# A change to a kernel

A Trainium2 kernel in Tile for eight cores. Each change is traced through the code before it is run; then its result is given, and at the end why.

## The inputs

From the reference program:

~~~python
kernel_name = 'mk_adj_preln_d2_adj_r2_16781a'
_drawn_inputs = setup_float32
def setup_float32(seed: int=0):
    np.random.seed(seed)
    _w = jnp.asarray
    def _rec_inputs():
        import jax
        import jax.numpy as jnp
        _gk = jax.random.key(0)
        x = -0.0002928 + 1 * jax.random.normal(jax.random.fold_in(_gk, 1), (4096, 256), jnp.float32)
        _a = jax.random.bernoulli(jax.random.fold_in(_gk, 2), 0.000976562, (4096, 4096))
        _af = _a.astype(jnp.float32)
        adj = _af
        return (x, adj)
    x, adj = _rec_inputs()
    def _L0_gnn_setup():
        import jax, jax.numpy as jnp
        import numpy as np
        N = 4096
        D_IN = 256
        D_OUT = 256
        NEG_BIG = -9000000000000000.0
        key = jax.random.key(0)
        kx, ka, kw, kb, kn, ke = jax.random.split(key, 6)
        x = jax.random.normal(kx, (N, D_IN), dtype=jnp.float32)
        adj = (jax.random.uniform(ka, (N, N)) > 0.9).astype(jnp.float32)
        stdv = 1.0 / np.sqrt(D_OUT)
        weight = jax.random.uniform(kw, (D_IN, D_OUT), minval=-stdv, maxval=stdv, dtype=jnp.float32)
        bias = jax.random.uniform(kb, (D_OUT,), minval=-stdv, maxval=stdv, dtype=jnp.float32)
        node_w = jax.random.uniform(kn, (D_IN, 1), minval=-1.0, maxval=1.0, dtype=jnp.float32)
        stdv_e = 1.0 / np.sqrt(D_IN)
        edge_w = jax.random.uniform(ke, (D_IN, D_IN), minval=-stdv_e, maxval=stdv_e, dtype=jnp.float32)
        return {'x': x, 'adj': adj, 'weight': weight, 'bias': bias, 'node_w': node_w, 'edge_w': edge_w}
    _L0_gnn_all = _L0_gnn_setup()
    _L0_gnn_in = {k: v for k, v in _L0_gnn_all.items() if k in ('weight', 'bias', 'node_w', 'edge_w')}
    del _L0_gnn_all
    def _L1_gnn_setup():
        import jax, jax.numpy as jnp
        import numpy as np
        N = 4096
        DIN = 256
        DOUT = 256
        key = jax.random.key(0)
        k1, k2, k3 = jax.random.split(key, 3)
        H_in = jax.random.normal(k1, (N, DIN), dtype=jnp.float32)
        u = jax.random.uniform(k2, (N, N), dtype=jnp.float32)
        upper = (u < 0.005).astype(jnp.float32)
        upper = jnp.triu(upper, k=1)
        A = upper + upper.T
        limit = np.sqrt(6.0 / (DIN + DOUT)).astype(np.float32)
        W = jax.random.uniform(k3, (DIN, DOUT), dtype=jnp.float32, minval=-limit, maxval=limit)
        return {'H_in': H_in, 'A': A, 'W': W}
    _L1_gnn_all = _L1_gnn_setup()
    _L1_gnn_in = {k: v for k, v in _L1_gnn_all.items() if k in ('W',)}
    del _L1_gnn_all
    return {'x': x, 'adj': adj, 'L0_gnn_weight': _L0_gnn_in['weight'], 'L0_gnn_bias': _L0_gnn_in['bias'], 'L0_gnn_node_w': _L0_gnn_in['node_w'], 'L0_gnn_edge_w': _L0_gnn_in['edge_w'], 'L1_gnn_W': _L1_gnn_in['W']}
def setup_float32(seed=0):
    import zlib
    import numpy as np
    out = dict(_drawn_inputs(seed))
    spreads = {}
    factors = {'L0_gnn_weight': 8.0, 'L0_gnn_node_w': 8.0, 'L0_gnn_edge_w': 8.0}
    for name, (base, spread) in spreads.items():
        noise = np.random.default_rng([zlib.crc32(name.encode()), seed]).standard_normal(out[name].shape)
        drawn = base * np.exp(spread * noise) if base else spread * noise
        out[name] = jnp.asarray(drawn.astype(out[name].dtype))
    for name, factor in factors.items():
        out[name] = (out[name] * factor).astype(out[name].dtype)
    return out
def setup_inputs():
    return {k: jnp.asarray(v).astype(jnp.bfloat16) for k, v in setup_float32(0).items()}
~~~

## The kernel

This version passes the check below.

~~~python
from contextlib import ExitStack
import concourse.bass as bass
from concourse import mybir
from concourse import masks
from concourse.libnrt import CoreAddress, get_dma_mask_from_physical
from concourse.replica_groups import logical_to_physical_core_id
F32 = mybir.dt.float32
BF = mybir.dt.bfloat16
ALU = mybir.AluOpType
ACT = mybir.ActivationFunctionType
AX = mybir.AxisListType
RG = [list(range(8))]
NEG = -9000000000000000.0
EPS = 1e-5
R8 = ("core_a", "core_b", "hbm")
def input_shard_spec():
    return {"adj": (R8, None), "x": (R8, None)}
def kernel(tc, ins, outs):
    with ExitStack() as es:
        _body(tc, ins, outs, es)
def _body(tc, ins, outs, es):
    nc = tc.nc
    adj, x = ins["adj"], ins["x"]
    W0, B0 = ins["L0_gnn_weight"], ins["L0_gnn_bias"]
    NW, EW, W1 = ins["L0_gnn_node_w"], ins["L0_gnn_edge_w"], ins["L1_gnn_W"]
    out = outs[0]
    V, S, T, G, SP = nc.vector, nc.scalar, nc.tensor, nc.gpsimd, nc.sync
    sb = es.enter_context(tc.sbuf_pool(name="sb", bufs=1))
    wk = es.enter_context(tc.sbuf_pool(name="wk", bufs=2))
    pse = es.enter_context(tc.psum_pool(name="pe", bufs=2))
    pst = es.enter_context(tc.psum_pool(name="pt", bufs=2))
    pso = es.enter_context(tc.psum_pool(name="po", bufs=1))
    psm = es.enter_context(tc.psum_pool(name="pm", bufs=1))
    es.enter_context(tc.manual_schedule())
    def sync_after(late, early, why):
        tc.add_manual_dep(late.ins, early.ins.name,
                          mybir.DependencyInfo(mybir.DependencyClass.Sync, mybir.DependencyReason.DATA), reason=why)
    xs = sb.tile([128, 4, 256], BF, name="xs")
    xv = x[:, :].rearrange("(t p) d -> p t d", p=128)
    SP.dma_start(out=xs[:, 0:1, :], in_=xv[:, 0:1, :])
    ew = sb.tile([128, 2, 256], BF, name="ew")
    SP.dma_start(out=xs[:, 1:2, :], in_=xv[:, 1:2, :])
    SP.dma_start(out=ew[:], in_=EW[:, :].rearrange("(a p) d -> p a d", p=128))
    SP.dma_start(out=xs[:, 2:4, :], in_=xv[:, 2:4, :])
    adjn = [sb.tile([128, 4096], BF, name=f"adjn{t}") for t in range(4)]
    SP.dma_start(out=adjn[0][:], in_=adj[0:128, :])
    nwb = sb.tile([128, 256], BF, name="nwb")
    bb = sb.tile([128, 256], BF, name="bb")
    w0 = sb.tile([128, 2, 256], BF, name="w0")
    w1 = sb.tile([128, 2, 256], BF, name="w1")
    SP.dma_start(out=nwb[:], in_=NW[:, 0:1].rearrange("d o -> o d").broadcast_to([128, 256]))
    nc.scalar.preload_act_table_set("natural_log_exp_and_others")
    ident = sb.tile([128, 128], BF, name="ident")
    masks.make_identity(nc, ident[:])
    identf = sb.tile([128, 128], F32, name="identf")
    V.tensor_copy(identf[:], ident[:])
    onesf = sb.tile([128, 128], F32, name="onesf")
    V.memset(onesf[:], 1.0)
    epst = sb.tile([128, 1], F32, name="epst")
    V.memset(epst[:], EPS)
    hT = [sb.tile([128, 8, 256], BF, name=f"hT{t}", tag=f"hT{t}") for t in range(4)]
    hN = [sb.tile([128, 8, 256], BF, name=f"hN{t}") for t in range(4)]
    la = sb.tile([128, 8, 4], F32, name="la")
    lg = sb.tile([128, 4], F32, name="lg")
    mv1 = sb.tile([128, 4, 2], F32, name="mv1")
    r1 = sb.tile([128, 4], F32, name="r1")
    b1 = sb.tile([128, 4], F32, name="b1")
    hb = sb.tile([128, 4, 256], BF, name="hb")
    hn = sb.tile([128, 4, 256], BF, name="hn")
    hTo = sb.tile([128, 4, 256], BF, name="hTo")
    qT = sb.tile([128, 2, 512], BF, name="qT")
    mm = sb.tile([128, 2, 256], BF, name="mm")
    et = sb.tile([128, 2, 256], BF, name="et")
    sts = {}
    def stats(t):
        sts[t] = wk.tile([128, 6], F32, name="st")
        V.bn_stats(sts[t][:], xs[:, t, :])
    def aggr(t):
        V.bn_aggr(mv1[:, t, :], sts[t][:])
    def rstd(a, b):
        S.activation(r1[:, a:b], mv1[:, a:b, 1], ACT.Ln, bias=epst[:])
        S.activation(r1[:, a:b], r1[:, a:b], ACT.Exp, scale=-0.5)
    def norm(t):
        V.scalar_tensor_tensor(b1[:, t:t + 1], mv1[:, t, 0:1], -1.0, r1[:, t:t + 1], ALU.mult, ALU.mult)
        V.tensor_scalar(hn[:, t, :], xs[:, t, :], r1[:, t:t + 1], b1[:, t:t + 1], ALU.mult, ALU.add)
    tps = {}
    def transp(t):
        tps[t] = pst.tile([128, 2, 128], BF, name="tp", tag="pt")
        for kh in range(2):
            T.transpose(tps[t][:, kh, :], hn[:, t, kh * 128:(kh + 1) * 128], ident[:])
    evs = {}
    def evac_h(t):
        src = tps[t][:].rearrange("p a b -> p (a b)")
        if t == 3:
            evs[t] = S.activation(hTo[:, t, :], src, ACT.Relu)
        else:
            evs[t] = V.tensor_scalar(hTo[:, t, :], src, 0.0, None, ALU.max)
    def relu_h(t):
        S.activation(hb[:, t, :], xs[:, t, :], ACT.Relu, bias=b1[:, t:t + 1], scale=r1[:, t:t + 1])
    qps = {}
    def q_mm(a, b):
        qp = psm.tile([128, 2, 128], F32, name="qp", tag="pm")
        n = (b - a) * 128
        for k2 in range(2):
            for kh in range(2):
                T.matmul(qp[:, k2, :n], lhsT=mm[:, kh, k2 * 128:(k2 + 1) * 128],
                         rhs=hTo[:, a:b, kh * 128:(kh + 1) * 128], start=(kh == 0), stop=(kh == 1))
        qps[a] = qp
    def q_ev(a, b):
        S.copy(qT[:, :, a * 128:b * 128], qps[a][:, :, :(b - a) * 128])
    cc0 = tc.collective(replica_groups=RG, shared_outs=[d[:] for d in hT + hN] + [la[:]], sems=9)
    cc = cc0.__enter__()
    waits = []
    def send(c, dst, src, sem):
        waits.append((dst, sem, c.remote_dma_broadcast_einops(dst[:], src, remote_sem=sem, repeat="R p f -> S p R f")))
    def settle(c):
        for dst, sem, inc in waits:
            c.wait_inc(sem, inc, acquire=[dst[:]])
        waits.clear()
    wz = sb.tile([128, 512], BF, name="wz")
    V.memset(wz[:], 0.0)
    warm = pse.tile([128, 2, 512], F32, name="warm", tag="e")
    for k in range(6):
        T.matmul(warm[:, k % 2, :], lhsT=wz[:, 0:128], rhs=wz[:], start=True, stop=True)
    stats(0)
    aggr(0)
    rstd(0, 1)
    stats(1)
    norm(0)
    transp(0)
    aggr(1)
    rstd(1, 2)
    stats(2)
    aggr(2)
    evac_h(0)
    send(cc, hT[0], hTo[:, 0, :], cc.sems[0])
    etp = pst.tile([128, 2, 2, 128], BF, name="etp", tag="pt")
    for kh in range(2):
        for nh in range(2):
            T.transpose(etp[:, nh, kh, :], ew[:, kh, nh * 128:(nh + 1) * 128], ident[:])
    S.copy(et[:], etp[:].rearrange("p a b c -> p a (b c)"))
    mp = pse.tile([128, 2, 256], F32, name="mp", tag="e")
    for kh in range(2):
        for nh in range(2):
            T.matmul(mp[:, kh, :], lhsT=et[:, nh, kh * 128:(kh + 1) * 128], rhs=et[:, nh, :], start=(nh == 0), stop=(nh == 1))
    norm(1)
    transp(1)
    stats(3)
    aggr(3)
    S.copy(mm[:], mp[:])
    rstd(2, 4)
    evac_h(1)
    send(cc, hT[1], hTo[:, 1, :], cc.sems[1])
    q_mm(0, 1)
    norm(2)
    transp(2)
    q_ev(0, 1)
    norm(3)
    evac_h(2)
    send(cc, hT[2], hTo[:, 2, :], cc.sems[2])
    def send_n(t, gate):
        send(cc, hN[t], hb[:, t, :], cc.sems[4 + t])
        sync_after(cc.last_trigger, gate, "hN order")
    jks = []
    def LOGIT(t):
        jk = wk.tile([128, 256], F32, name="jk", bufs=4)
        G.tensor_tensor(jk[:], hfs[t][:], nwb[:], ALU.mult)
        jks.append(jk)
    def LOGSUM(t):
        S.activation(jks[t][:], jks[t][:], ACT.Copy, accum_out=lg[:, t:t + 1])
    adjT = sb.tile([128, 32, 512], BF, name="adjT")
    x1 = sb.tile([128, 4, 256], F32, name="x1")
    gb = sb.tile([128, 4, 256], BF, name="gb")
    dinv = sb.tile([128, 4], F32, name="dinv")
    deg4 = sb.tile([128, 4, 4], F32, name="deg4")
    deg1 = sb.tile([128, 4], F32, name="deg1")
    na = sb.tile([128, 4], F32, name="na")
    gA = [sb.tile([128, 8, 256], BF, name=f"gA{t}") for t in range(4)]
    ngm = sb.tile([128, 1], F32, name="ngm")
    cms = [sb.tile([128, 4], F32, name=f"cm{t}") for t in range(4)]
    nmxs = [sb.tile([128, 1], F32, name=f"nmx{t}") for t in range(4)]
    pss = [sb.tile([128, 4], F32, name=f"ps{t}") for t in range(4)]
    scs = [sb.tile([128, 1], F32, name=f"sc{t}") for t in range(4)]
    xbs = [sb.tile([128, 256], F32, name=f"xb{t}") for t in range(4)]
    def pview(ap, c):
        return ap.rearrange("p (r t q) -> p t r q", r=8, t=4)[:, c]
    def r8(ap):
        return ap.rearrange("p (r q) -> p r q", r=8)
    nms, eps_, ems, pbs, pts, ptts, ops, ups = {}, {}, {}, {}, {}, {}, {}, {}
    def NM(n):
        t, c = divmod(n, 4)
        nms[n] = wk.tile([128, 1024], BF, name="nm", bufs=3)
        V.tensor_scalar(r8(nms[n][:]), pview(adjn[t][:], c), 0.0, NEG, ALU.is_le, ALU.mult)
    last_e = {}
    def E(n, between=None):
        t, c = divmod(n, 4)
        ep = eps_[n] = pse.tile([128, 2, 512], F32, name="ep", tag="e")
        for hh in range(2):
            if hh and between:
                between()
            for kh in range(2):
                last_e[n] = T.matmul(ep[:, hh, :], lhsT=qT[:, kh, t * 128:(t + 1) * 128],
                         rhs=hT[c][:, 4 * hh:4 * hh + 4, kh * 128:(kh + 1) * 128], start=(kh == 0), stop=(kh == 1))
    def MSK(n):
        t, c = divmod(n, 4)
        ems[n] = wk.tile([128, 1024], F32, name="em", bufs=6)
        V.tensor_tensor_reduce(ems[n][:], eps_[n][:].rearrange("p a b -> p (a b)"), nms[n][:],
                               1.0, -3.0e38, ALU.add, ALU.max, cms[t][:, c:c + 1])
        if c == 3:
            V.tensor_reduce(nmxs[t][:], cms[t][:], axis=AX.X, op=ALU.max, negate=True)
    def EXP(n):
        t, c = divmod(n, 4)
        pbs[n] = wk.tile([128, 1024], BF, name="pb", bufs=5)
        S.activation(pbs[n][:], ems[n][:], ACT.Exp, bias=nmxs[t][:], accum_out=pss[t][:, c:c + 1])
    def MUL(n):
        t, c = divmod(n, 4)
        (G if n in (2, 3, 5, 7, 9) else V).tensor_tensor(r8(pbs[n][:]), r8(pbs[n][:]), pview(adjn[t][:], c), ALU.mult)
    def PT(n):
        pts[n] = pst.tile([128, 8, 128], BF, name="ptp", tag="pt")
        for r in range(8):
            T.transpose(pts[n][:, r, :], pbs[n][:, r * 128:(r + 1) * 128], ident[:])
    def DPT(n):
        ptts[n] = wk.tile([128, 8, 128], BF, name="ptt", bufs=5)
        SP.dma_start_transpose(out=ptts[n][:], in_=pbs[n][:])
    def EVM(n):
        t, c = divmod(n, 4)
        ptts[n] = wk.tile([128, 8, 128], BF, name="ptt", bufs=5)
        V.tensor_tensor(ptts[n][:], pts[n][:], adjT[:].rearrange("p (r t) i -> p t r i", t=4)[:, c, :, t * 128:(t + 1) * 128], ALU.mult)
    def EV(n, eng):
        ptts[n] = wk.tile([128, 8, 128], BF, name="ptt", bufs=5)
        if eng == 0:
            S.copy(ptts[n][:], pts[n][:])
        else:
            V.tensor_copy(ptts[n][:], pts[n][:])
    def PV(n):
        t, c = divmod(n, 4)
        if c == 0:
            ops[t] = pso.tile([128, 2, 128], F32, name="op")
        for dh in range(2):
            for r in range(8):
                T.matmul(ops[t][:, dh, :], lhsT=hN[c][:, r, dh * 128:(dh + 1) * 128], rhs=ptts[n][:, r, :],
                         start=(c == 0 and r == 0 and dh == 0), stop=(c == 3 and r == 7 and dh == 1))
    def DEG(n):
        t, c = divmod(n, 4)
        dj = wk.tile([128, 1024], BF, name="dj", bufs=1)
        if t >= 2:
            V.tensor_scalar(dj[:], adjn[t][:, c * 1024:(c + 1) * 1024], 1.0, 0.0, ALU.mult, ALU.add, accum_out=deg4[:, t, c:c + 1])
            return
        S.activation(dj[:], adjn[t][:, c * 1024:(c + 1) * 1024], ACT.Copy, accum_out=deg4[:, t, c:c + 1])
    def SC(t):
        V.reduce_sum(scs[t][:], pss[t][:], axis=AX.X)
        V.reduce_sum(deg1[:, t:t + 1], deg4[:, t, :], axis=AX.X)
        V.reciprocal(scs[t][:], scs[t][:])
        V.tensor_scalar(deg1[:, t:t + 1], deg1[:, t:t + 1], 1.0, None, ALU.add)
        V.tensor_scalar(scs[t][:], scs[t][:], na[:, t:t + 1], None, ALU.mult)
    def XB(t):
        G.tensor_tensor(xbs[t][:], xs[:, t, :], bb[:], ALU.add)
    ots, mvs, r2s, b2s = {}, {}, {}, {}
    def OEV(t):
        ots[t] = wk.tile([128, 2, 128], BF, name="ot")
        V.tensor_copy(ots[t][:], ops[t][:])
    def U(t):
        ups[t] = psm.tile([128, 256], F32, name="up", tag="pm")
        for dh in range(2):
            T.matmul(ups[t][:], lhsT=ots[t][:, dh, :], rhs=w0[:, dh, :], start=(dh == 0), stop=(dh == 1))
    def X1a(t):
        V.scalar_tensor_tensor(x1[:, t, :], ups[t][:], scs[t][:], xbs[t][:], ALU.mult, ALU.add)
    def X1b(t):
        sts[t] = wk.tile([128, 6], F32, name="st")
        V.bn_stats(sts[t][:], x1[:, t, :])
    def X1c(t):
        mvs[t] = wk.tile([128, 2], F32, name="mv2")
        V.bn_aggr(mvs[t][:], sts[t][:])
    def X1d(t):
        r2s[t] = wk.tile([128, 1], F32, name="r2")
        V.tensor_scalar(r2s[t][:], mvs[t][:, 1:2], EPS, deg1[:, t:t + 1], ALU.add, ALU.mult)
    def X1(t):
        X1a(t)
        X1b(t)
        X1c(t)
        X1d(t)
    def LNR(t):
        S.activation(r2s[t][:], r2s[t][:], ACT.Ln)
        S.activation(r2s[t][:], r2s[t][:], ACT.Exp, scale=-0.5)
    def B2(t):
        b2s[t] = wk.tile([128, 1], F32, name="b2")
        V.scalar_tensor_tensor(b2s[t][:], mvs[t][:, 0:1], -1.0, r2s[t][:], ALU.mult, ALU.mult)
    def GR(t):
        S.activation(gb[:, t, :], x1[:, t, :], ACT.Relu, bias=b2s[t][:], scale=r2s[t][:])
    settle(cc)
    def tile3():
        transp(3)
        evac_h(3)
        send(cc, hT[3], hTo[:, 3, :], cc.sems[3])
        settle(cc)
        d1 = SP.dma_start(out=adjn[1][:], in_=adj[128:256, :])
        sync_after(d1, evs[3], "adj1 behind hT")
    E(0, tile3)
    hfs = []
    for t in range(4):
        hfs.append(wk.tile([128, 256], F32, name="hf", bufs=4))
        S.activation(hfs[t][:], xs[:, t, :], ACT.Relu, bias=b1[:, t:t + 1], scale=r1[:, t:t + 1])
    for t in range(4):
        relu_h(t)
    NM(0)
    NM(1)
    MSK(0)
    send_n(0, last_e[0])
    send_n(1, last_e[0])
    for t in range(4):
        LOGIT(t)
    NM(2)
    E(1)
    q_mm(1, 2)
    q_ev(1, 2)
    MSK(1)
    DEG(0)
    NM(3)
    E(2)
    d2 = SP.dma_start(out=adjn[2][:], in_=adj[256:384, :])
    sync_after(d2, last_e[1], "adj2 behind hN1")
    send_n(2, last_e[2])
    send_n(3, last_e[2])
    MSK(2)
    DEG(1)
    for t in range(4):
        LOGSUM(t)
    E(3)
    q_mm(2, 3)
    q_ev(2, 3)
    MSK(3)
    DEG(2)
    EXP(0)
    E(4)
    q_mm(3, 4)
    q_ev(3, 4)
    NM(4)
    NM(5)
    MSK(4)
    MUL(0)
    EXP(1)
    send(cc, la, lg[:], cc.sems[8])
    settle(cc)
    cc0.__exit__(None, None, None)
    E(5)
    MSK(5)
    MUL(1)
    DEG(3)
    NM(6)
    NM(7)
    SP.dma_start(out=bb[:], in_=B0[:].rearrange("(o d) -> o d", o=1).broadcast_to([128, 256]))
    SP.dma_start(out=w0[:], in_=W0[:, :].rearrange("(a p) d -> p a d", p=128))
    def adjt(c):
        SP.dma_start_transpose(out=adjT[:, c * 4:(c + 1) * 4, :], in_=adj[:, c * 512:(c + 1) * 512])
    SP.dma_start(out=adjn[3][:], in_=adj[384:512, :])
    SP.dma_start(out=w1[:], in_=W1[:, :].rearrange("(a p) d -> p a d", p=128))
    adjt(0)
    def NODE0():
        lmx = sb.tile([128, 1], F32, name="lmx")
        V.reduce_max(lmx[:], la[:], axis=AX.XY)
        sm = psm.tile([128, 128], F32, name="smt", tag="pm")
        T.transpose(sm[:1, :], lmx[:], identf[:])
        gm = sb.tile([1, 1], F32, name="gm")
        V.reduce_max(gm[:], sm[:1, :], axis=AX.X)
        smb = psm.tile([128, 1], F32, name="smb", tag="pm")
        T.matmul(smb[:], lhsT=onesf[:1, :], rhs=gm[:], start=True, stop=True)
        V.tensor_scalar(ngm[:], smb[:], -1.0, None, ALU.mult)
    def NODE1():
        le = sb.tile([128, 32], F32, name="le")
        ls = sb.tile([128, 1], F32, name="ls")
        S.activation(le[:], la[:].rearrange("p a b -> p (a b)"), ACT.Exp, bias=ngm[:], accum_out=ls[:])
        S.activation(na[:], lg[:], ACT.Exp, bias=ngm[:])
        ssb = psm.tile([128, 1], F32, name="ssb", tag="pm")
        T.matmul(ssb[:], lhsT=onesf[:], rhs=ls[:], start=True, stop=True)
        rs = sb.tile([128, 1], F32, name="rs")
        V.reciprocal(rs[:], ssb[:])
        V.tensor_scalar(na[:], na[:], rs[:], None, ALU.mult)
    yq = []
    fills = [(t, q, dh, r) for t in range(3) for q in range(4) for dh in range(2) for r in range(8)]
    def l1mm(t, q, dh, r, stop=False):
        T.matmul(yq[q][:, dh, :], lhsT=gA[t][:, r, dh * 128:(dh + 1) * 128], rhs=adjT[:, 4 * r + t, q * 128:(q + 1) * 128],
                 start=(t == 0 and r == 0 and dh == 0), stop=stop)
    def L1(k, lim=3):
        if not yq:
            for i in range(2):
                y = pse.tile([128, 2, 512], F32, name="yp", tag="e")
                yq.extend(y[:, j, 0:256].rearrange("p (a b) -> p a b", a=2) for j in range(2))
        for _ in range(k):
            if not fills or fills[0][0] > lim:
                return
            l1mm(*fills.pop(0))
    def L1own(t):
        for dh in range(2):
            T.matmul(yq[t][:, dh, :], lhsT=gb[:, t, dh * 128:(dh + 1) * 128], rhs=ident[:], start=False, stop=False)
    ccg0 = ccg = None
    def sendg(t):
        send(ccg, gA[t], gb[:, t, :], ccg.sems[t])
        settle(ccg)
    dm = range(4, 8)
    pv_at = {n: n + 1 for n in range(16)}
    adjt_at = {4: [], 5: [1], 6: [2], 7: [3, 4, 5, 6, 7]}
    for n in range(17):
        t, c = divmod(n - 5, 4)
        old = t if t in (0, 1) else None
        if n == 4:
            for k in range(4):
                XB(k)
        if n == 9:
            ccg0 = tc.collective(replica_groups=RG, shared_outs=[g[:] for g in gA], sems=4)
            ccg = ccg0.__enter__()
            sendg(0)
        if n + 6 < 16:
            E(n + 6)
        if n == 2:
            NODE0()
        if n == 3:
            NODE1()
        if n < 16 and n not in dm:
            PT(n)
        if c == 0 and old is not None:
            OEV(t)
        if n + 6 < 16:
            MSK(n + 6)
        for m in range(16):
            if pv_at[m] == n:
                PV(m)
        if n >= 12:
            L1(16 if n < 13 else 24, 0 if n < 14 else 1)
        if c == 0 and old is not None:
            U(t)
        if n == 14:
            U(2)
        if n + 2 < 16:
            EXP(n + 2)
        if c == 2 and old is not None:
            X1d(t)
            LNR(t)
        if c == 3 and old is not None:
            GR(t)
            if n >= 9:
                sendg(t)
        if n < 12 and n not in dm:
            EV(n, 0 if n in (1, 3, 8, 9) else 1)
        x1t = t if c == 1 and old is not None else None
        if x1t is not None:
            X1a(t)
        if n + 8 < 16:
            NM(n + 8)
        if x1t is not None:
            X1b(t)
        if n + 2 < 12:
            MUL(n + 2)
            if n + 2 in dm:
                DPT(n + 2)
                for a in adjt_at[n + 2]:
                    adjt(a)
        if x1t is not None:
            X1c(t)
        if c == 0 and old is not None:
            SC(t)
        if c == 2 and old is not None:
            B2(t)
        if n + 4 < 8:
            DEG(n + 4)
        for k in {9: [8], 10: [9, 10], 11: [11, 12], 12: [13], 13: [14], 14: [15]}.get(n, []):
            DEG(k)
        if 12 <= n < 16:
            EVM(n)
        if n == 12:
            SC(2)
        if n == 13:
            OEV(2)
        if n == 14:
            X1(2)
            LNR(2)
        if n == 15:
            B2(2)
            GR(2)
            sendg(2)
            SC(3)
    OEV(3)
    U(3)
    X1(3)
    LNR(3)
    B2(3)
    GR(3)
    send(ccg, gA[3], gb[:, 3, :], ccg.sems[3])
    settle(ccg)
    ccg0.__exit__(None, None, None)
    S.activation(dinv[:], deg1[:], ACT.Ln)
    S.activation(dinv[:], dinv[:], ACT.Exp, scale=-0.5)
    fills.sort(key=lambda f: f[1])
    def L1q(q):
        k = len([f for f in fills if f[1] == q])
        L1(k)
        L1own(q)
    oA = hT
    cco0 = tc.collective(replica_groups=RG, shared_outs=[o[:] for o in oA], sems=4)
    cco = cco0.__enter__()
    ov = out[:, :].rearrange("(r t p) d -> t p r d", r=8, p=128)
    def last(q):
        for dh in range(2):
            for r in range(8):
                l1mm(3, q, dh, r, stop=(dh == 1 and r == 7))
    yts, zps, zs = {}, {}, {}
    def YT(q):
        yts[q] = wk.tile([128, 2, 128], BF, name="yt")
        V.tensor_copy(yts[q][:], yq[q])
    def ZP(q):
        zps[q] = (psm if q % 2 else pso).tile([128, 256], F32, name="zp", tag="pm" if q % 2 else "op")
        for dh in range(2):
            T.matmul(zps[q][:], lhsT=yts[q][:, dh, :], rhs=w1[:, dh, :], start=(dh == 0), stop=(dh == 1))
    def ZO(q):
        z = wk.tile([128, 256], F32, name="z")
        V.scalar_tensor_tensor(z[:], zps[q][:], dinv[:, q:q + 1], x1[:, q, :], ALU.mult, ALU.add)
        V.tensor_tensor(oA[q][:, 0, :], z[:], x1[:, q, :], ALU.max)
    def OUT():
        for arm in tc.SwitchCoreId([mybir.EngineType.Pool, mybir.EngineType.SP]):
            node, chip = arm.node_id_4, arm.logical - arm.logical % 8
            phys = [logical_to_physical_core_id(chip + r, node) for r in range(8)]
            me, to = arm.logical % 8, CoreAddress.from_physical(phys[0])
            if me:
                for q in range(4):
                    cco.remote_dma(oA[q][:, me, :], oA[q][:, 0, :], remote_sem=cco.sems[q], pid=to.pnc, routing_id=to.rid,
                                   dma_engine_mask=get_dma_mask_from_physical(phys[me], phys[0]))
            else:
                cco.wait_entry_barrier(synchronizes=[])
                n_inc = sum(get_dma_mask_from_physical(p, phys[0]).bit_count() for p in phys[1:])
                for q in range(4):
                    cco.wait_inc(cco.sems[q], n_inc, acquire=[oA[q][:, 1:8, :]])
                    SP.dma_start(out=ov[q], in_=oA[q][:])
    L1q(0)
    L1(60)
    last(0)
    YT(0)
    L1q(1)
    last(1)
    ZP(0)
    YT(1)
    ZO(0)
    L1q(2)
    last(2)
    ZP(1)
    YT(2)
    ZO(1)
    L1q(3)
    last(3)
    ZP(2)
    YT(3)
    ZO(2)
    ZP(3)
    ZO(3)
    OUT()
    cco0.__exit__(None, None, None)
~~~

## The check

Each version is built for the chip and then run in the instruction-level simulator with its race detector on. The run must end, and the outputs must be finite and agree with the reference within bounds. A version can fail by a data race, a semaphore race, a deadlock, NaN or inf, wrong values, a read of memory that it has not written, or a refusal by the build. The simulator fills memory that was never written with NaN and refuses most reads of bytes that still belong to an earlier tile. Tile gives a tile its slot at its first write; tiles of one tag take their slots in the order in which the code first writes them, while other ready work may be reordered; a deadlock over slots is found when the kernel is built. The race detector takes semaphore waits and drains, with what follows from them, as order. Queue order serves between TensorE's matmuls and transposes, except in the row-tile case below; on another engine it does not order a compute instruction's write after an earlier compute instruction's read, whatever the distance. It also counts as data races, when nothing orders them, two engines on one PSUM bank and 32-partition quadrant, reads included; two matmuls from different row tiles of one tiling mode into one bank and quadrant; and two Pool instructions in which different Q7 cores both read or both write the same 16 partitions, the cores being counted from each operand's start partition. A wait on an engine's compute instruction covers its earlier compute instructions. Most reads of SBUF or PSUM bytes last written under another tensor's name are refused, padding included.

## Change 1, to the kernel above

~~~diff
--- before.py
+++ after.py
@@ -396,7 +396,7 @@
     def sendg(t):
         send(ccg, gA[t], gb[:, t, :], ccg.sems[t])
         settle(ccg)
-    dm = range(4, 8)
+    dm = range(0)
     pv_at = {n: n + 1 for n in range(16)}
     adjt_at = {4: [], 5: [1], 6: [2], 7: [3, 4, 5, 6, 7]}
     for n in range(17):
@@ -405,7 +405,7 @@
         if n == 4:
             for k in range(4):
                 XB(k)
-        if n == 9:
+        if n == 8:
             ccg0 = tc.collective(replica_groups=RG, shared_outs=[g[:] for g in gA], sems=4)
             ccg = ccg0.__enter__()
             sendg(0)
@@ -437,10 +437,10 @@
             LNR(t)
         if c == 3 and old is not None:
             GR(t)
-            if n >= 9:
+            if n >= 8:
                 sendg(t)
         if n < 12 and n not in dm:
-            EV(n, 0 if n in (1, 3, 8, 9) else 1)
+            EV(n, 0 if n in (1, 3, 5, 6, 7, 8, 9) else 1)
         x1t = t if c == 1 and old is not None else None
         if x1t is not None:
             X1a(t)
@@ -450,9 +450,8 @@
             X1b(t)
         if n + 2 < 12:
             MUL(n + 2)
-            if n + 2 in dm:
-                DPT(n + 2)
-                for a in adjt_at[n + 2]:
+            if n == 0:
+                for a in range(1, 8):
                     adjt(a)
         if x1t is not None:
             X1c(t)
~~~

### Trace

1. The diff, in order.
 - `dm = range(0)` replaces `range(4, 8)`. Blocks 4 to 7 leave `DPT` and take `PT` (tag "pt", two PSUM slots) and `EV` (tag "ptt", five slots).
 - `if n == 8:` replaces `if n == 9:`. The block that opens the second collective and runs `sendg(0)` moves one trip earlier. Its `sendg(0)` touches `gb`, `gA[0]` and `ccg.sems[0]`.
 - `if n >= 8:` replaces `if n >= 9:` behind `GR(t)`. It touches the same buffers.
 - The `EV` engine list gains 5, 6 and 7, so those evacuations run on ScalarE.
 - The `DPT` call goes, and `adjt(1)` to `adjt(7)` are all issued at n = 0. They touch `adjT` and the SP queue.

2. First hunk: `PT(n)` for n = 4..7.
 - `pts[n]` is [128, 8, 128] BF, 2048 bytes per partition, which is one bank. PSUM stays at 4 banks for "e", 2 for "pt", 1 for "op" and 1 for "pm", so 8 in all.
 - Trip n = 4: `PT(4)` reads `pbs[4]`, written by `EXP(4)` and multiplied by `MUL(4)`, both in trip 2. Its "pt" slot was that of `pts[2]`, whose reader `EV(2, 1)` ran in trip 2.
 - Trip 7: `PT(7)` takes the slot of `pts[5]`, whose reader `EV(5, 0)` is in trip 5.
 - The two slots alternate and each is freed two trips back, so no cycle over slots appears here.

3. Does each `PV(m)` still find its `ptts[m]`? `pv_at` gives m + 1. `EV(4)` writes `ptts[4]` in trip 4 and `PV(4)` reads it in trip 5; `EV(7)` in trip 7 serves `PV(7)` in trip 8. The guard `if n < 12 and n not in dm` is true for 4 to 7, since `range(0)` is empty. With five "ptt" slots, `ptts[9]` reuses that of `ptts[4]`, read in trip 5.

4. The "pb" tag also has five slots. `EXP(n + 2)` in trip n writes `pbs[n + 2]` over `pbs[n - 3]`, whose last reader is now `PT(n - 3)` in trip n - 3. At n = 7, `pbs[9]` follows `pbs[4]`, read in trip 4. This closes.

5. Second hunk: when is `gb[:, 0, :]` written? The only writer of `gb` is `S.activation(gb[:, t, :], x1[:, t, :], ACT.Relu, ...)` in `GR(t)`. In the loop it is reached by `if c == 3 and old is not None:` with `t, c = divmod(n - 5, 4)`.
 - n = 0: divmod(-5, 4) = (-2, 3), `old` is None, no `GR`.
 - n = 4: divmod(-1, 4) = (-1, 3), `old` is None, no `GR`.
 - n = 5, 6, 7: (0, 0), (0, 1), (0, 2), giving `OEV`/`U`/`SC`, then `X1a` to `X1c`, then `X1d`/`LNR`/`B2`.
 - n = 8: (0, 3), so `GR(0)` runs in this trip.
 - n = 12: (1, 3), so `GR(1)` runs.

6. Where in trip 8 does `sendg(0)` stand against `GR(0)`? The block `if n == 8:` is near the top of the body, before `E(14)`, `PT(8)`, `MSK(14)`, `PV(7)` and `EXP(10)`. `GR(t)` comes after all of these. So the first `sendg(0)` is written before `GR(0)`.
 - `sendg(0)` calls `send(ccg, gA[0], gb[:, 0, :], ccg.sems[0])`, which issues `remote_dma_broadcast_einops` with `gb[:, 0, :]` as source.
 - Before the change this block ran at the top of trip 9, one trip after `GR(0)`, and the old `n >= 9` kept trip 8 from sending twice.

7. Could something else have filled `gb[:, 0, :]` earlier? `gb = sb.tile([128, 4, 256], BF, name="gb")` is a declaration with no write. There is no memset of it, no DMA into it, and `L1own` only reads it. No other tile shares the name, and "sb" has one buffer. At the first `sendg(0)` the tile has not had a first write at all, so it has not even been given a slot. The broadcast reads bytes nothing has written under that name. Dependency tracking cannot help: a read ahead of the write in the traced code makes the later `GR(0)` a write after the read, not a producer for it.

8. Third hunk: after `GR(0)`, `n >= 8` is true at n = 8, so `sendg(0)` runs a second time. `gA[0]` is broadcast again on `ccg.sems[0]`, and `settle` issues a second wait on it. Two sends meeting on one semaphore with the same destination may also raise a semaphore or data race. How `wait_inc` accumulates its thresholds is not in the printed lines. This fault comes after step 7's read in any case. `sendg(1)` in trip 12 and `sendg(2)` in trip 15 each still run once, after their `GR`.

9. Fourth hunk: `EV(5..7, 0)` is `S.copy` from a PSUM bank to SBUF in BF. ScalarE may read PSUM at any dtype, and the bank belongs to one tile, so no operand rule is broken.

10. Fifth hunk: at n = 0, after `MUL(2)`, `adjt(1)` to `adjt(7)` go out on SP behind `adjt(0)`.
 - They read the input `adj` and write disjoint `adjT[:, c*4:(c+1)*4, :]`. The first readers are `EVM(12)` and `L1` in trip 12, far later.
 - The Trainium skill warns that transposing DMAs on two different streams in flight together corrupt each other; here all are issued from SP, one stream, and `DPT` is gone. No wait that served another reader disappears with it, since `PT` takes its place.

11. Weighing. The attention hunks hold together. The moved collective block does not: on every schedule its first send reads `gb[:, 0, :]` in trip 8 ahead of `GR(0)`, the only writer. NaN in `gA[0]` would be a consequence of that read, and the doubled send on `ccg.sems[0]` is a later and less certain fault. The forecast is a refusal over a read of memory never written.

Verdict before the run: it reads memory that it has not written, or goes out of bounds (chance of passing: 3 in 100).

### Result

The version read memory that it had not written, or went out of bounds.

~~~text
concourse.bass_interp.WorkerFailure: Worker process crashed during simulation: 5 (exit code 1), 6 (exit code 1), 7 (exit code 1), 8 (exit code 1)
Worker 5 raised RuntimeError: Attempt to read data for sbuf tensor gb_234 (id: 46) accessed memory that's uninitialized
(The other workers' errors are in this exception's `raised`, and on stderr.)
~~~

## Trying a fix

Steps 5 to 7 found it: `gb_234` is `gb`, which workers 5 to 8 read in the first `sendg(0)` at n = 8, before `GR(0)`. That call must go; the guarded `sendg(t)` already sends once after `GR(0)`, which also removes step 8's double send.

~~~diff
--- before.py
+++ after.py
@@ -409,5 +409,4 @@
             ccg0 = tc.collective(replica_groups=RG, shared_outs=[g[:] for g in gA], sems=4)
             ccg = ccg0.__enter__()
-            sendg(0)
         if n + 6 < 16:
             E(n + 6)
~~~

The collective still opens in trip 8, and its first send now follows `GR(0)`, the writer of its source. Each of `ccg.sems[0]` to `ccg.sems[3]` gets one send and one announced count. No tile is added. The remaining risk is a hidden fault in the new `PT` and `EV` path for blocks 4 to 7 or in the seven early transposes; their slots close by the trip counts, so a pass is likely. Chance of passing: 88 in 100.

The patched version passed the check.

The pass confirms that deleting the early `sendg(0)` is enough in the simulator; the patched version was not run on a chip. It cures the fault, adds no order, and gives up only the send that had no written source. Restoring `n == 9` and `n >= 9` would also mend it. One reading goes too far: "workers 5 to 8 read" rests on worker 5's error alone. The other hunks were not tested one by one.

## Why change 1 failed

The deciding rule, that a read needs an earlier write, is the check's and the message's. In the kernel before the change, the block at `if n == 9:` stood at the top of trip 9, after `GR(0)` in trip 8, which protected the send.

On a chip the first send would carry whatever bytes lay there; the second would rewrite `gA[0]` with the right ones. Whether `L1` could see the bad bytes was not run.

The trace in hindsight. Steps 5 to 7 decided it. A side remark in step 6 is false: it says the old `n >= 9` "kept trip 8 from sending twice". In the old code `ccg` was still None until the block at n = 9, so a send in trip 8 would have had no collective, and the guard kept the trip from calling it. Step 8's doubled send was real in the failing code, but the "second wait" is a second announced count: `wait_inc` holds no engine by default. The run stopped at the read, so the effect of the doubled send was not run; the patched version sends once. Its pass also clears, in the simulator and together, the `PT`/`EV` hunks and the early `adjt` calls, which it keeps.

To carry over. When a block that sends a buffer is moved to an earlier loop trip, work out the trip and the place within that trip of the buffer's first write, and check that no other call left in the trip now sends it a second time.
